# A change to a kernel

A Trainium2 kernel in raw Bass for eight cores. Each change is traced through the code before it is run; then its result is given, and at the end why.

## The inputs

From the reference program:

~~~python
kernel_name = 'mk_adaln_attn_ffn_d1_seqx_r4_4f79ca'
~~~

The reference program's inputs, by name, type and shape, before any split over the cores:

~~~text
x: float32 [8, 512, 256]
cond_256: float32 [8, 64]
L0_cond_Wq: float32 [256, 256]
L0_cond_Wk: float32 [256, 256]
L0_cond_Wv: float32 [256, 256]
L0_cond_Wo: float32 [256, 256]
L0_cond_g1w: float32 [256, 64]
L0_cond_g1b: float32 [256]
L0_cond_b1w: float32 [256, 64]
L0_cond_b1b: float32 [256]
L0_cond_g2w: float32 [256, 64]
L0_cond_g2b: float32 [256]
L0_cond_b2w: float32 [256, 64]
L0_cond_b2b: float32 [256]
L0_cond_gate_w: float32 [1024, 256]
L0_cond_hid_w: float32 [1024, 256]
L0_cond_out_w: float32 [256, 1024]
L0_attn_Wq: float32 [256, 256]
L0_attn_Wk: float32 [256, 256]
L0_attn_Wv: float32 [256, 256]
L0_attn_Wo: float32 [256, 256]
L0_attn_bo: float32 [256]
L0_cond2_q_right: float32 [4, 64]
L0_cond2_spectral_gate: float32 [1, 1, 1, 64]
L0_ffn_w_qr: float32 [4, 256]
L0_ffn_w_kvr: float32 [4, 256]
L0_ffn_w_q: float32 [4, 512, 256]
L0_ffn_w_kv: float32 [4, 1024, 256]
L0_ffn_w_out: float32 [4, 256, 512]
L0_ffn_null_kv: float32 [2, 4, 8, 1, 64]
L0_ffn_null_token: float32 [1, 1, 256]
~~~

## The kernel

This version passes the check below. Parts that the changes do not touch are left out, as marked.

~~~python
from contextlib import ExitStack
import numpy as np
import concourse.bass as bass
from concourse import mybir
F32 = mybir.dt.float32
F32R = mybir.dt.float32r
BF16 = mybir.dt.bfloat16
ALU = mybir.AluOpType
ACT = mybir.ActivationFunctionType
AX = mybir.AxisListType.X
P = 128
NCORES = 8
NB, L, D = 1, 512, 256
NT, ND = L // P, D // P
H, DH = 16, 16
# ... lines 16 to 55 left out
def phase_dense(nc, t, dr):
    with ExitStack() as ctx:
        ps, co, x1, lcol = t["ps"], t["co"], t["x1"], t["logits"]
        stack_q, x1T, rot = t["stack_q"], t["x1T"], t["rot"]
        NG = H // 4
        NPAIR = H // 2
        def kept(name, shape, dt=F32):
            return ctx.enter_context(nc.sbuf_tensor(name, shape, dt))
        def bank(k, n=1):
# ... lines 65 to 96 left out
        with ExitStack() as first:
            def early(name, shape, dt=F32):
                return first.enter_context(nc.sbuf_tensor(name, shape, dt))
            heads_t = early("heads_t", [P, NG // 2, L])
            wa = early("wa", [P, WA_N])
            stack_k = early("stack_k", [P, NPAIR, L], F32R)
# ... lines 103 to 163 left out
        s = {n: ctx.enter_context(nc.semaphore(n)) for n in (
            "x_loaded", "consts", "w_first", "w_rest", "raw_loaded", "wb_loaded", "setup_pool", "sel_loaded",
            "link", "squares", "norm_steps", "hn", "hn_act", "hTa_ps", "hTa_ready", "qk_ps", "hi_ready", "lo_ready",
            "sel_ps", "stack_ready", "v_ps", "va_ready", "s_ps", "smax", "m_ps", "mrow_ready", "mrow_back",
            "st_ps", "exp_done", "pv_done", "osb_ready", "last_osb", "den_ps", "shares_done", "turned_back",
# ... lines 169 to 186 left out
        STEPS = NT * NG
# ... lines 188 to 201 left out
        def weigh_bank(g, half):
            return 1 if half and g == NG - 1 else 6
        def half_cols(half):
            return slice(half * 2 * P, (half + 1) * 2 * P)
        def den_bank(g, half):
            return 4 if g == NG - 1 and half == 0 else 7
# ... lines 208 to 210 left out
        def _(sp):
# ... lines 212 to 225 left out
            for g in range(NG):
# ... lines 227 to 307 left out
        def _(act):
# ... lines 309 to 319 left out
            def stacked(pair):
                act.wait_ge(s["sel_ps"], pair + 1)
                act.activation(stack_q[:, pair, :], bank(SEL_BANKS[pair][0]), ACT.Copy).then_inc(s["stack_ready"], 1)
                act.activation(stack_k[:, pair, :], bank(SEL_BANKS[pair][1]), ACT.Identity, bias=const("minus"))\
                    .then_inc(s["stack_ready"], 1)
            def values_a(c):
                act.wait_ge(s["v_ps"], c + 1)
                if c == 0:
                    act.wait_ge(s["setup_pool"], 3)
                for odd in range(2):
                    act.activation(va[:, 2 * c:2 * c + 2, :, :].rearrange("p t (g o j) d -> p (t g) o j d", g=2, o=2)
                                   [:, :, odd, :, DH * odd:DH * odd + DH],
                                   bank(7).rearrange("p (t o j d) -> p t o j d", t=4, o=2, j=4)[:, :, odd, :, :],
                                   ACT.Copy).then_inc(s["va_ready"], 1)
            def maxima_row(g):
                act.wait_ge(s["m_ps"], g + 1)
                need(act, "mrow_back", 32 * g)
                act.activation(mrow[:, :], bank(maxima_bank(g))[0:4, :], ACT.Copy).then_inc(s["mrow_ready"], 1)
            def exps(h):
                step, b = h // 2, h % 2
                act.wait_ge(s["st_ps"], 2 * h + 2)
                if step >= 2 and b == 0:
                    act.wait_ge(s["pv_done"], step - 1)
                act.activation(p_t[:, step % 2, 2 * b:2 * b + 2, :], halves(bank(exp_banks(h), 2)), ACT.Exp, scale=0.25)\
                    .then_inc(s["exp_done"], 1)
            def heads_out(g):
                act.wait_ge(s["pv_done"], NT * (g + 1))
                act.activation(osb[:, g % 2, :], bank(6), ACT.Copy).then_inc(s["osb_ready"], 1)
            def last_heads_out():
                act.wait_ge(s["pv_done"], STEPS)
                act.wait_ge(s["den_ps"], 2)
                act.activation(osb[:, 1, half_cols(0)], bank(weigh_bank(NG - 1, 0))[:, half_cols(0)], ACT.Copy)\
                    .then_inc(s["osb_ready"], 1)
            def shares_back(half):
                act.wait_ge(s["turned_back"], half + 2)
                act.activation(heads_t[:, 1, half_cols(half)], bank(BACK_BANKS[1][half])[:, half_cols(half)], ACT.Copy)\
                    .then_inc(s["oT_ready"], 1)
            def gate_tanh(m):
                act.wait_ge(s["gate_ps"], m + 1)
                need(act, "tg2_ready", m - 1)
                act.activation(tg[:, m % 2, :], bank(2 + m % 2), ACT.Tanh, scale=0.5).then_inc(s["tg_ready"], 1)
            def gated_high(m):
                act.wait_ge(s["sg_done"], m + 1)
                need(act, "down_ps", m - 1)
                act.activation(gT_hi[:, m % 2, :], gT[:, m % 2, :], ACT.Copy).then_inc(s["g_hi"], 1)
            def turned(ps_name, base, out, ready):
                for d in range(ND):
                    act.wait_ge(s[ps_name], d + 1)
                    act.activation(out[:, d, :], bank(base + d), ACT.Copy).then_inc(s[ready], 1)
            def local_exp(v):
                act.wait_ge(s["lneg_ready"], v + 1)
                for u in range(2):
                    c = 2 * v + u
                    act.activation(lp[:, v, u, :], bank(2 + v % 2)[:, 2 * P * u:2 * P * u + 2 * P],
                                   ACT.Exp, bias=lneg[:, c:c + 1],
                                   accum_out=lden[:, c:c + 1]).then_inc(s["lexp"], 1)
            def local_back(v):
                act.wait_ge(s["lt_ps"], v + 1)
                act.activation(lpT[:, v, :, :, :], bank(v % 2).rearrange("p (u c n) -> p u c n", u=2, c=2),
                               ACT.Copy).then_inc(s["lt_ready"], 1)
            act.wait_ge(s["x_loaded"], 16)
            squares_of(0, x1, hn_a, ms)
            scaled(0, x1, hn_a, inv)
            act.wait_ge(s["hn"], 2)
            act.wait_ge(s["hTa_ps"], ND)
            act.activation(hT_a[:, 1, :], bank(5), ACT.Identity, scale=gb[:, 1:2], bias=gb[:, 3:4]).then_inc(s["hTa_ready"], 1)
            act.wait_ge(s["sel_loaded"], 16)
            for strip in (0, 2):
                act.activation(sel[:, strip, :, :], sel_raw, ACT.Copy, scale=const("strips")[:, strip:strip + 1])
            for o in range(3):
                high_part(o)
            stacked(0)
            high_part(3)
            stacked(1)
            values_a(0)
            stacked(2)
            values_a(1)
            for pair in range(3, 6):
                stacked(pair)
            maxima_row(0)
            for pair in range(6, NPAIR):
# ... lines 401 to 407 stand in the diff
            last_heads_out()
            shares_back(0)
            shares_back(1)
            act.wait_ge(s["xm_ready"], 1)
            squares_of(1, xm, hn_b, ms_b)
            scaled(1, xm, hn_b, inv_b)
            for d in range(ND):
                act.wait_ge(s["hTb_ps"], d + 1)
                if d:
                    act.wait_ge(s["hTb_ready"], 1)
                act.activation(hTb_hi[:, d, :], bank(d), ACT.Identity, scale=gb[:, 4 + d:5 + d],
                               bias=gb[:, 6 + d:7 + d]).then_inc(s["hTb_high"], 1)
            for m in range(NM):
                gate_tanh(m)
                if m:
                    gated_high(m - 1)
                if m == 2:
                    act.wait_ge(s["wall_loaded"], 16)
                    act.activation(t["nk_hi"][:, :, :], t["wall"][:, :, WC["nk"][0]:WC["nk"][1]], ACT.Copy)\
                        .then_inc(s["null_high"], 1)
            gated_high(NM - 1)
            act.wait_ge(s["hid_ps"], NM)
            for d in range(ND):
                act.wait_ge(s["down_ps"], NM + d)
                act.activation(hTb_hi[:, d, :], bank(6 + d), ACT.Copy).then_inc(s["yT_ready"], 1)
            act.wait_ge(s["nvw_ps"], 1)
            for g in range(G):
                act.activation(null_out[:, g, :], bank(0)[STRIP * g:STRIP * (g + 1), 0:D], ACT.Copy)\
                    .then_inc(s["nvw_steps"], 1)
            act.wait_ge(s["lqk_ps"], 1)
            act.activation(lqT[:, :], bank(2), ACT.Copy, scale=DH ** -0.5).then_inc(s["lqk_ready"], 1)
            def linear_keys(u):
                act.wait_ge(s["lin_ps"], u + 1)
                k_ps = bank(4 + u)[:, NLIN * DH:2 * NLIN * DH]
                if u == NT - 1:
                    act.activation(wc[:, :, :], bank(7)[:, ROUTING:ROUTING + 4 * G].rearrange("p (k n) -> p k n", k=ND), ACT.Copy)\
                        .then_inc(s["tables"], 1)
                act.activation(k_pos[:, u, :], k_ps, ACT.Relu)
                act.activation(k_e[:, u, :], k_ps, ACT.Relu, scale=-1.0).then_inc(s["k_parts"], 1)
                if u == NT - 1:
                    act.wait_ge(s["k_parts"], NT)
                    act.activation(k_e[:, :, :], k_e[:, :, :], ACT.Exp, scale=-1.0).then_inc(s["ke_ready"], 1)
            for u in range(NT):
                linear_keys(u)
            local_exp(0)
            local_exp(1)
            act.wait_ge(s["lin_read"], NT)
            act.activation(q_e[:, :, :], q_e[:, :, :], ACT.Exp).then_inc(s["qe_ready"], 1)
            local_exp(2)
            local_exp(3)
            for v in range(NV):
                if v == 2:
                    for a in range(2):
                        act.wait_ge(s["ql_ps"], a + 1)
                        act.activation(qlT[:, a, :], bank(4 + a)[0:LW, :], ACT.Copy).then_inc(s["ql_ready"], 1)
                local_back(v)
                if v + 4 < NV:
                    local_exp(v + 4)
            act.wait_ge(s["lo_ps"], 1)
            act.activation(locT[:, :], bank(5), ACT.Copy).then_inc(s["locT_ready"], 1)
            turned("x1T_ps", 4, x1T, "x1T_ready")
            act.wait_ge(s["lg_ps"], 1)
            act.activation(lcol[:, :, :], bank(2)[:, 0:NT * 2 * G].rearrange("p (t r) -> p t r", t=NT), ACT.Copy)
        @block.tensor
        def _(pe):
            def transposes(src, base, ready, each, done=0, second_half=None):
                for k in range(NT):
                    if second_half is None:
                        pe.wait_ge(s[each], k // 2 + 1)
                    else:
                        pe.wait_ge(s[(each, second_half)[k // 2]], done + k % 2 + 1)
                    for d in range(ND):
                        last = pe.transpose(bank(base + d)[:, k * P:(k + 1) * P],
                                            src[:, k, d * P:(d + 1) * P], ident)
                        if k == NT - 1:
                            last.then_inc(s[ready], 1)
            def keep_warm(n, b, idle=stack_k[:, 0, :]):
                for _ in range(n):
                    pe.matmul(bank(b), idle[:, 0:P], idle, start=True, stop=True)
            def project(o):
                for k in range(ND):
                    pe.wait_ge(s["hTa_ready"], ND)
                    last = pe.matmul(bank(QK_BANKS[o]), (wq, wk)[o % 2][:, k, (o // 2) * P:(o // 2 + 1) * P],
                                     hT_a[:, k, :], start=(k == 0), stop=(k == ND - 1))
                last.then_inc(s["qk_ps"], 1)
            def select(pair):
                m, strip = pair // 4, pair % 4
                pe.wait_ge(s["hi_ready"], 2 if pair < 2 else 4)
                pe.wait_ge(s["lo_ready"], 2 if pair < 2 else 4)
                if pair != 2:
                    need(pe, "stack_ready", 2 if pair == 1 else 2 * (pair - 1))
                for part, src in enumerate((qk_hi, qk_lo)):
                    for o in range(2):
                        at = (strip + 2 * o) % 4
                        rows = slice(64 * (at // 2), 64 * (at // 2) + 64)
                        last = pe.matmul(bank(SEL_BANKS[pair][o]), sel[rows, at, 2 * o + part, :],
                                         src[rows, 2 * m + o, :], start=(part == 0), stop=(part == 1))
                last.then_inc(s["sel_ps"], 1)
            def values_a(k):
                if k == 0:
                    pe.wait_ge(s["w_rest"], 48)
                if k == 2:
                    pe.wait_ge(s["va_ready"], 2)
                for d in range(ND):
                    last = pe.matmul(bank(7)[:, (k % 2) * D:(k % 2 + 1) * D], hT_a[:, d, k * P:(k + 1) * P], wv[:, d, :],
                                     start=(d == 0), stop=(d == ND - 1))
                if k % 2:
                    last.then_inc(s["v_ps"], 1)
            def scores(u):
                pair, c, e = unit(u)
                rows = slice(64 * e, 64 * e + 64)
                pe.wait_ge(s["stack_ready"], 2 * (pair + 1))
                if u == LEAD + 2:
                    pe.wait_ge(s["mrow_ready"], 1)
                elif u - 3 in M_AFTER:
                    pe.wait_ge(s["mrow_ready"], M_AFTER.index(u - 3) + 2)
                else:
                    need(pe, "smax", u - 1 if u - 1 in M_AFTER or u - 2 in M_AFTER else u - 2)
                pe.matmul(bank(score_bank(u)), stack_q[rows, pair, c * P:(c + 1) * P], stack_k[rows, pair, :],
                          start=True, stop=True).then_inc(s["s_ps"], 1)
            def maxima(g):
                if g == 0:
                    pe.wait_ge(s["smax"], 4 * NT)
                    pe.wait_ge(s["va_ready"], 4)
                else:
                    pe.wait_ge(s["smax"], max(4 * NT * (g + 1), M_AFTER[g - 1] - 1))
                for k in range(NT):
                    last = pe.transpose(bank(maxima_bank(g))[0:4, k * P:(k + 1) * P], mtok[:, k, 4 * g:4 * g + 4], ident)
                last.then_inc(s["m_ps"], 1)
            def scores_less_max(h):
                step, b = h // 2, h % 2
                g, kt = step // NT, step % NT
                if kt == 0 and b == 0:
                    pe.wait_ge(s["mrow_back"], 32 * (g + 1))
# ... lines 542 to 547 stand in the diff
                    pe.matmul(bank(exp_banks(h) + e), stack_k[rows, pair, kt * P:(kt + 1) * P],
                              stack_q[rows, pair, :], start=True, stop=True).then_inc(s["st_ps"], 1)
            def weigh(step, half):
                g, kt = step // NT, step % NT
                pe.wait_ge(s["exp_done"], 2 * step + 2)
                if kt == 0 and g and half == 0:
                    pe.wait_ge(s["osb_ready"], g)
                if step == STEPS - NT and half:
                    pe.wait_ge(s["smax"], UNITS)
                cols = half_cols(half)
                for j in range(4):
                    last = pe.matmul(bank(weigh_bank(g, half))[STRIP * j:STRIP * (j + 1), cols],
                                     va[:, kt, 4 * g + j, :], p_t[:, step % 2, j, cols],
                                     start=(kt == 0 and (half == 0 or g == NG - 1)), stop=(kt == NT - 1),
                                     skip_group_check=True)
                if half or step == STEPS - 1:
                    last.then_inc(s["pv_done"], 1)
            def turned_heads(g, tiles=range(NT)):
                half = tiles[0] // 2
                if half:
                    pe.wait_ge(s["last_osb"], 1)
                else:
                    pe.wait_ge(s["osb_ready"], g + 1)
                    need(pe, "shares_done", g)
                for k in tiles:
                    last = pe.transpose(bank(den_bank(g, half))[:, k * P:(k + 1) * P], osb[:, g % 2, k * P:(k + 1) * P], ident)
                last.then_inc(s["den_ps"], 1)
            def shares_back(pair, tiles=range(NT)):
                half = tiles[0] // 2
                if pair == 0:
                    pe.wait_ge(s["mrow_ready"], NG)
                pe.wait_ge(s["shares_done"], 2 + 2 * pair + half)
                for k in tiles:
                    last = pe.transpose(bank(BACK_BANKS[pair][half])[:, k * P:(k + 1) * P], shares_tok[:, pair, k, :], ident)
                last.then_inc(s["turned_back"], 1)
            def output_a(pair, tiles):
                pe.wait_ge(s["oT_ready"], 1 + pair * (1 + tiles[0] // 2))
                if pair == 0:
                    pe.wait_ge(s["w_rest"], 48)
                for k in tiles:
                    last = pe.matmul(bank(SUM_BANKS[k // 2])[:, (k % 2) * D:(k % 2 + 1) * D],
                                     heads_t[:, pair, k * P:(k + 1) * P], wo[:, pair, :],
                                     start=(pair == 0 and k % 2 == 0), stop=(pair == 1 and k % 2 == 1),
                                     skip_group_check=True)
                    if pair and k % 2:
                        last.then_inc(s["ao_ps"], 1)
            def routing_weights():
                pe.wait_ge(s["rot_ready"], 4 * ND)
                wr = const("wr").rearrange("p (k n) -> p k n", k=ND)
                for d in range(ND):
                    for k in range(ND):
                        last = pe.matmul(bank(7)[:, ROUTING + d * 2 * G:ROUTING + (d + 1) * 2 * G],
                                         rot_t[:, k, :, :].rearrange("p i c -> p (i c)")[:, d * P:(d + 1) * P],
                                         wr[:, k, :], start=False, stop=(k == ND - 1), skip_group_check=True)
                return last
            def high_products(out, weights, cols, k):
                for wt in weights:
                    pe.matmul(out, wt[:, k, cols], hTb_hi[:, k, :], start=(k == 0 and wt is weights[0]), stop=False)
            def low_products(out, weights, cols):
                for k in range(ND):
                    last = pe.matmul(out, weights[0][:, k, cols], hTb_lo[:, k, :], start=False, stop=(k == ND - 1))
                return last
            def gate_parts(m):
                cols = slice(m * P, (m + 1) * P)
                return (bank(2 + m % 2), (gate_hi, gate_lo), cols), (bank(4 + m % 2), (hid_hi, hid_lo), cols)
            def first_gate_hidden():
                pe.wait_ge(s["mlp_lo"], 3)
                for k in range(ND):
                    pe.wait_ge(s["hTb_high"], k + 1)
                    for m in range(2):
                        for part in gate_parts(m):
                            high_products(*part, k)
                pe.wait_ge(s["hTb_low"], ND)
                for m in range(2):
                    gate, hidden = gate_parts(m)
                    low_products(*gate).then_inc(s["gate_ps"], 1)
                    low_products(*hidden).then_inc(s["hid_ps"], 1)
            def gate_hidden(m):
                gate, hidden = gate_parts(m)
                need(pe, "tg2_ready", m - 1)
# ... lines 628 to 686 left out
                if v < 2:
                    pe.wait_ge(s["lv_ready"], 2)
                else:
                    pe.wait_ge(s["lt_ready"], v - 1)
                for u in range(2):
                    for c in range(0 if u or v % 4 > 1 else 1, 2):
                        last = pe.transpose(bank(v % 2)[:, (2 * u + c) * P:(2 * u + c + 1) * P],
                                            lp[:, v, u, c * P:(c + 1) * P], ident)
                last.then_inc(s["lt_ps"], 1)
            def contexts():
                pe.wait_ge(s["lv_ready"], 2)
                pe.wait_ge(s["kk_ready"], 1)
                for u in range(NU):
                    for a in range(2):
                        row = BLK * (u % 2)
                        c = (2 * (u // 4) + a) * LH * CW
                        last = pe.matmul(bank(4 + u % 4)[0:LW, c:c + LH * CW],
                                         k_e[row:row + BLK, u // 2, a * LW:(a + 1) * LW],
                                         vb[row:row + BLK, u // 2, NLOC + LH * a:NLOC + LH * (a + 1), 0:CW],
                                         start=True, stop=True)
                last.then_inc(s["ctx_ps"], 1)
            def linear_queries():
                pe.wait_ge(s["qn_ready"], 1)
                pe.wait_ge(s["ctx_read"], NU)
                for a in range(2):
                    for k in range(NT):
                        last = pe.transpose(bank(4 + a)[0:LW, k * P:(k + 1) * P],
                                            q_e[:, k, a * LW:(a + 1) * LW], ident)
                    last.then_inc(s["ql_ps"], 1)
            def linear_out():
                pe.wait_ge(s["ql_ready"], 2)
                pe.wait_ge(s["ctx_ready"], 1)
                for a in range(2):
                    for u in range(NU):
                        last = pe.matmul(bank(6 + a)[0:LW, BLK * (u + 1):BLK * (u + 2)],
                                         ctxn[:, 2 * u + a, :], qlT[:, a, BLK * (u + 1):BLK * (u + 2)],
                                         start=True, stop=True)
                    last.then_inc(s["lin_out_ps"], 1)
            def local_out():
                pe.wait_ge(s["ql_ready"], 2)
                for u in range(NT):
                    pe.wait_ge(s["lt_ready"], NV // 2 + 2 + 2 * (u // 2))
                    for c in ((0, 1) if u else (1,)):
                        for h in range(NLOC):
                            last = pe.matmul(bank(5)[STRIP * h:STRIP * (h + 1), u * P:(u + 1) * P],
                                             vb[:, u - 1 + c, h, :], lpT[:, local_half(h, u // 2), u % 2, c, :],
                                             start=(c == 0 or u == 0), stop=(c == 1))
                last.then_inc(s["lo_ps"], 1)
            def linear_to_output(tiles):
                pe.wait_ge(s["linT_ready"], 2)
                for k in tiles:
                    for a in range(2):
                        pe.matmul(bank(6 + k // 2)[:, (k % 2) * D:(k % 2 + 1) * D], linT[:, a, k * P:(k + 1) * P],
                                  bwo_lin[0:LW, a, :], start=(k % 2 == 0 and a == 0), stop=False,
                                  skip_group_check=True)
            def local_to_output():
                pe.wait_ge(s["locT_ready"], 1)
                for k in range(NT):
                    last = pe.matmul(bank(6 + k // 2)[:, (k % 2) * D:(k % 2 + 1) * D], locT[:, k * P:(k + 1) * P],
                                     bwo_loc, start=False, stop=(k % 2 == 1), skip_group_check=True)
                    if k % 2:
                        last.then_inc(s["y_ps"], 1)
            pe.wait_ge(s["setup_pool"], 1)
            def warm(n):
                for _ in range(n):
                    pe.matmul(bank(0)[:, 0:D], osb[:, 0, 0:P], osb[:, 0, 0:D], start=True, stop=True)
            warm(WARM)
            pe.wait_ge(s["consts"], 32)
            transposes(hn_a, 4, "hTa_ps", "hn", 0, "hn_act")
            warm(2)
            pe.wait_ge(s["w_first"], 16)
            for o in range(3):
                project(o)
            select(0)
            project(3)
            work = [((select, 1),), ((values_a, 0),), ((values_a, 1),), ((select, 2),), ((values_a, 2),),
                    ((values_a, 3), (select, 3)), ((select, 4),), ((select, 5),), ((maxima, 0),), ((select, 6),),
                    ((select, 7),), ()]
            for n, stages in enumerate(work):
                for u in range(2 * n, 2 * n + 2):
# ... lines 767 to 780 stand in the diff
                    if u in M_AFTER[:2]:
# ... lines 782 to 812 stand in the diff
            shares_back(1, range(2, NT))
            output_a(1, range(0, 2))
            output_a(1, range(2, NT))
            for c in range(2):
                pe.wait_ge(s["xm_ready"], c + 1)
                residual(range(2 * c, 2 * c + 2))
            pe.wait_ge(s["mlp_hi"], 3)
            idle = down_hi[:, 0:2, :].rearrange("p k n -> p (k n)")
            keep_warm(2, 5, idle)
            transposes(hn_b, 0, "hTb_ps", "hn", 2, "hn_act")
            first_gate_hidden()
            for m in range(2, NM):
                gate_hidden(m)
                down(m - 2)
            down(NM - 2)
            down(NM - 1)
            null_values()
            pe.wait_ge(s["wb_parts"], 2)
            def summed(out, products):
                for n, (x, wt) in enumerate(products):
                    last = pe.matmul(out, x, wt, start=(n == 0), stop=(n == len(products) - 1))
                return last
            for o, (hi, lo) in enumerate((blq, blk)):
                for k in range(ND):
                    pe.wait_ge(s["yT_ready"], k + 1)
                    for part in (hi, lo):
                        pe.matmul(bank(2 + o), part[:, k, :], hTb_hi[:, k, :],
                                  start=(k == 0 and part is hi), stop=False)
            for o, (hi, lo) in enumerate((blq, blk)):
                for k in range(ND):
                    pe.wait_ge(s["hTb_low"], ND + k + 1)
                    last = pe.matmul(bank(2 + o), hi[:, k, :], hTb_lo[:, k, :], start=False, stop=(k == ND - 1))
                last.then_inc(s["lqk_ps"], 1)
            def by_token(tile, weights):
                hi, lo = weights
                cols = slice(tile * P, (tile + 1) * P)
                return [pair for k in range(ND) for pair in ((hTb_hi[:, k, cols], hi[:, k, :]), (hTb_hi[:, k, cols], lo[:, k, :]),
                                                             (hTb_lo[:, k, cols], hi[:, k, :]))]
            def linear_parts(u):
                last = summed(bank(4 + u)[:, 0:2 * NLIN * DH], by_token(u, blin))
                if u == NT - 1:
                    last = routing_weights()
                last.then_inc(s["lin_ps"], 1)
            def values_b(c):
                if c == 0:
                    pe.wait_ge(s["nvw_steps"], G)
                for h in range(2):
                    last = summed(bank(c)[:, h * D:(h + 1) * D], by_token(2 * c + h, bwv))
                last.then_inc(s["lv_ps"], 1)
            for u in range(NT):
                linear_parts(u)
            local_scores(0)
            values_b(0)
            values_b(1)
            local_scores(1)
            contexts()
            for v in range(NV):
                local_transposes(v)
                if v in (1, 3):
                    local_scores(v // 2 + 2)
                if v == 2:
                    linear_queries()
                if v == 4:
                    linear_out()
            linear_to_output(range(0, 2))
            local_out()
            linear_to_output(range(2, NT))
            local_to_output()
            transposes(x1, 4, "x1T_ps", "x1_ready")
            keep_warm(5, 3, idle)
            for d in range(ND):
                pe.wait_ge(s["x1T_ready"], d + 1)
                pe.wait_ge(s["tables"], 1)
                for k in range(NT):
                    last = pe.matmul(bank(2)[:, 2 * G * k:2 * G * (k + 1)], x1T[:, d, k * P:(k + 1) * P],
                                     wc[:, d, :], start=(d == 0 and k == 0), stop=(d == ND - 1 and k == NT - 1),
                                     skip_group_check=True)
            last.then_inc(s["lg_ps"], 1)
        @block.vector
        def _(dve):
# ... lines 893 to 906 left out
            def maxima(u):
                pair, c, e = unit(u)
                column = 4 * (pair // 2) + 2 * e + pair % 2
                dve.wait_ge(s["s_ps"], u + 1)
                dve.tensor_reduce(mtok[:, c, column:column + 1], bank(score_bank(u)), AX, ALU.max).then_inc(s["smax"], 1)
            def last_maxima_row():
                dve.wait_ge(s["m_ps"], NG)
                dve.wait_ge(s["mrow_back"], 32 * (NG - 1))
                dve.tensor_copy(mrow[:, :], bank(maxima_bank(NG - 1))[0:4, :]).then_inc(s["mrow_ready"], 1)
# ... lines 916 to 919 left out
            def last_heads_out():
                dve.wait_ge(s["pv_done"], STEPS + 1)
                dve.wait_ge(s["den_ps"], 2)
                dve.tensor_copy(osb[:, 1, half_cols(1)], bank(weigh_bank(NG - 1, 1))[:, half_cols(1)]).then_inc(s["last_osb"], 1)
# ... lines 924 to 934 left out
            def shares_back():
                dve.wait_ge(s["turned_back"], 1)
                dve.tensor_copy(heads_t[:, 0, :], bank(BACK_BANKS[0][0])).then_inc(s["oT_ready"], 1)
# ... lines 938 to 1067 left out
            for u in range(LEAD):
                if u == 2:
                    low_part(3)
                maxima(u)
            for u in range(LEAD, UNITS):
                maxima(u)
# ... lines 1074 to 1079 left out
            shares_back()
# ... lines 1081 to 1163 left out
def phase_routed(nc, t, dr):
    with ExitStack() as ctx:
        def sb(name, shape, dt=F32):
            return ctx.enter_context(nc.sbuf_tensor(name, shape, dt))
        ps, co, x1, logits = t["ps"], t["co"], t["x1"], t["logits"]
# ... lines 1169 to 1219 left out
        def bank(k, n=1):
# ... lines 1221 to 1233 left out
        s = {n: ctx.enter_context(nc.semaphore("c_" + n)) for n in (
# ... lines 1235 to 1238 left out
            "kT_ready", "v_ready", "s_ps", "fneg_ready", "exp_done", "frec_link", "p_ready",
# ... lines 1240 to 1309 left out
        def _(act):
# ... lines 1311 to 1349 left out
            def exps(n, u):
# ... lines 1351 to 1354 left out
                for a in range(4):
                    h, c = 4 * (u % 2) + a, 4 * u + a
                    act.activation(p[:, u // 2, h, :],
                                   bank(2 * (u % 2) + a // 2)[:, (a % 2) * S1:(a % 2 + 1) * S1],
                                   ACT.Exp, bias=fneg[:, c:c + 1],
                                   accum_out=fden[:, c:c + 1]).then_inc(s["exp_done"], 1)
# ... lines 1361 to 1385 left out
            for n in range(G):
# ... lines 1387 to 1392 left out
                elif n:
# ... lines 1394 to 1431 left out
        def _(pe):
            def keep_warm(n, b):
                for _ in range(n):
                    pe.matmul(bank(b), w_hi[:, 0, 0:P], w_hi[:, 0, 0:BANK], start=True, stop=True)
# ... lines 1436 to 1518 left out
            def scores(n, u):
# ... lines 1520 to 1524 left out
                elif u == 1:
                    need(pe, "pT_ready", n * 4)
                else:
                    pe.wait_ge(s["exp_done"], n * 16 + 4 * (u - 1))
# ... lines 1529 to 1534 left out
            def to_keys(n, c, b):
                pe.wait_ge(s["p_ready"], n * 2 + c + 1 + (b if c and n == G - 1 else 0))
                pe.wait_ge(s["exp_done"], n * 16 + 12 + 4 * c)
# ... lines 1538 to 1552 left out
            def weigh(n):
                for c in range(2):
                    pe.wait_ge(s["pT_ready"], n * 4 + 3 + c)
                    if c == 0:
                        if n < G - 1:
                            pe.wait_ge(s["score_ready"], n + 2)
                        pe.wait_ge(s["v_ready"], n + 1)
                    else:
                        pe.wait_ge(s["v_ready"], n + 1 if n == G - 1 else n + 2)
                    for b in range(2):
                        for hh in range(2):
                            h = 2 * (2 * c + b) + hh
                            last = pe.matmul(bank(5 - c)[64 * hh:64 * hh + 64, b * NQ:(b + 1) * NQ],
                                             v[:, n % 2, h * FD:(h + 1) * FD], pT[:, h, :], start=True, stop=True)
                    last.then_inc(s["o_ps"], 1)
# ... lines 1568 to 1623 left out
            keep_warm(3, 1)
# ... lines 1625 to 1629 left out
            for n in range(G):
# ... lines 1631 to 1636 left out
                if not more:
# ... lines 1638 to 1650 left out
                    weigh(n)
# ... lines 1652 to 1683 left out
                weigh(n)
# ... lines 1685 to 1690 left out
        def _(dve):
# ... lines 1692 to 1738 left out
            def maxima(n, u):
                dve.wait_ge(s["s_ps"], n * 4 + u + 1)
                need(dve, "exp_done", n * 16 - 4 * (3 - u))
                dve.tensor_reduce(fneg[:, 4 * u:4 * u + 4].rearrange("p (a c) -> p a c", a=2),
                                  bank(2 * (u % 2), 2).rearrange("p (a n) -> p a n", a=2)[:, :, 0:2 * S1]
                                  .rearrange("p a (c n) -> p a c n", c=2), AX, ALU.max, negate=True)\
                    .then_inc(s["fneg_ready"], 1)
            def reciprocals(n, c):
                dve.wait_ge(s["exp_done"], n * 16 + 8 * c + 8)
# ... lines 1748 to 1750 left out
            def last_probabilities(b):
                n, heads = G - 1, slice(4 * b, 4 * b + 4)
                sums = slice(FH + 4 * b, FH + 4 * b + 4)
                dve.wait_ge(s["exp_done"], n * 16 + 12 + 4 * b)
# ... lines 1755 to 1816 left out
            for n in range(G):
                more = n + 1 < G
                maxima(n, 0)
                maxima(n, 1)
                if n == 1:
                    compare(7)
                if not more:
                    maxima(n, 2)
                    reciprocals(n, 0)
                    maxima(n, 3)
# ... lines 1827 to 1832 left out
                if more:
                    maxima(n, 2)
# ... lines 1835 to 1842 left out
                if more:
                    maxima(n, 3)
# ... lines 1845 to 1881 left out
        t["ps"] = ctx.enter_context(nc.psum_tensor("ps", [P, 8 * BANK], F32))
# ... lines 1883 to 1975 left out
~~~

## The check

Each version is built for the chip and then run in the instruction-level simulator with its race detector on. The run must end, and the outputs must be finite and agree with the reference within bounds. A version can fail by a data race, a semaphore race, a deadlock, NaN or inf, wrong values, a read of memory that it has not written, or a refusal by the build. The simulator fills memory that was never written with NaN and refuses most reads of bytes that still belong to an earlier tile. The race detector takes semaphore waits and drains, with what follows from them, as order. Queue order serves between TensorE's matmuls and transposes, except in the row-tile case below; on another engine it does not order a compute instruction's write after an earlier compute instruction's read, whatever the distance. It also counts as data races, when nothing orders them, two engines on one PSUM bank and 32-partition quadrant, reads included; two matmuls from different row tiles of one tiling mode into one bank and quadrant; and two Pool instructions in which different Q7 cores both read or both write the same 16 partitions, the cores being counted from each operand's start partition. A wait on an engine's compute instruction covers its earlier compute instructions. Most reads of SBUF or PSUM bytes last written under another tensor's name are refused, padding included.

## Change 1, to the kernel above

~~~diff
--- before.py
+++ after.py
@@ -401,7 +401,7 @@
                 stacked(pair)
             for h in range(2 * STEPS):
                 exps(h)
-                if h in (3, 11):
+                if h in (4, 12):
                     maxima_row(h // 8 + 1)
                 if h in (9, 17):
                     heads_out(h // 8 - 1)
@@ -542,6 +542,7 @@
                 need(pe, "exp_done", h - 1)
                 if h == 1:
                     pe.wait_ge(s["smax"], LEAD)
+                    pe.wait_ge(s["stack_ready"], 2 * NPAIR)
                 pair = 2 * g + b
                 for e in range(2):
                     rows = slice(64 * e, 64 * e + 64)
@@ -767,14 +768,16 @@
                     scores(u)
                 for stage, which in stages:
                     stage(which)
-            pe.wait_ge(s["stack_ready"], 2 * NPAIR)
+            pe.wait_ge(s["stack_ready"], 2 * NPAIR - 2)
             pe.wait_ge(s["va_ready"], 4)
+            keep_warm(2, 4)
             for u in range(LEAD, FIRST):
                 scores(u)
             for h in range(2):
                 scores_less_max(h)
                 scores(FIRST + 2 * h)
                 scores(FIRST + 2 * h + 1)
+                keep_warm(2, 6)
             def score_and_maxima(u):
                 if u < UNITS:
                     scores(u)
@@ -782,31 +785,30 @@
                         maxima(M_AFTER.index(u) + 1)
             for h in range(2 * STEPS):
                 u = FIRST + 4 + 2 * h
-                if h % 2 == 0:
-                    if h:
-                        weigh(h // 2 - 1, 1)
-                    if h + 2 < 2 * STEPS:
-                        scores_less_max(h + 2)
-                    score_and_maxima(u)
-                    score_and_maxima(u + 1)
-                    if h in (20, 22, 26):
-                        turned_heads(h // 3 - 6)
-                    if h == 24:
-                        shares_back(0)
-                    if h in (28, 30):
-                        output_a(0, [h // 2 - 14])
-                else:
-                    if h + 2 < 2 * STEPS:
-                        scores_less_max(h + 2)
-                    else:
-                        pe.wait_ge(s["exp_done"], h)
-                        output_a(0, range(2, NT))
-                    score_and_maxima(u)
-                    weigh(h // 2, 0)
-                    score_and_maxima(u + 1)
-                    if h == 17:
-                        maxima(NG - 1)
+                opens_group = h in (10, 18, 26)
+                if h < 2:
+                    keep_warm(2, 6)
+                elif not opens_group:
+                    weigh(h // 2 - 1, h % 2)
+                score_and_maxima(u)
+                score_and_maxima(u + 1)
+                if opens_group:
+                    weigh(h // 2 - 1, 0)
+                if h + 2 < 2 * STEPS:
+                    scores_less_max(h + 2)
+                if h == 17:
+                    maxima(NG - 1)
+                if h in (19, 21, 27):
+                    turned_heads(h // 3 - 6 if h < 27 else 2)
+                if h == 23:
+                    shares_back(0)
+                if h in (28, 30):
+                    output_a(0, [h // 2 - 14])
+            pe.wait_ge(s["exp_done"], 2 * STEPS - 1)
+            output_a(0, [2])
+            weigh(STEPS - 1, 0)
             weigh(STEPS - 1, 1)
+            output_a(0, [3])
             turned_heads(NG - 1, range(0, 2))
             turned_heads(NG - 1, range(2, NT))
             shares_back(1, range(0, 2))
~~~

### Trace

1. The hunks, in order.
 - ACT: `maxima_row(1)` and `maxima_row(2)` move from after exps 3 and 11 to after exps 4 and 12 (`mrow`, `mrow_ready`).
 - PE `scores_less_max`: `h == 1` gains a wait for `stack_ready` 16.
 - PE prologue: the `stack_ready` wait falls from 16 to 14. `keep_warm(2, 4)` is added before the `LEAD` to `FIRST` scores, and `keep_warm(2, 6)` after each of two opening trips.
 - PE loop: scores now precede `scores_less_max(h+2)`. `weigh` shifts by an iteration, with `opens_group` at 10, 18, 26. `turned_heads` runs at 19, 21, 27 and `shares_back(0)` at 23. Two more `keep_warm(2, 6)` run at h 0 and 1.
 - PE tail: `output_a(0, [2])`, both halves of `weigh(15)`, then `output_a(0, [3])`.

2. ACT hunk. `exps(4)` has step 2, b 0, so it waits `pv_done` 1, which `weigh(0, 1)` gives at loop h=3. It also needs `st_ps` 10, from `scores_less_max(4)` at the end of h=2. Can PE wait for `mrow_ready` 2 before that? That wait sits at unit `M_AFTER[0] + 3`. The values of `M_AFTER` are left out. `max(4 * NT * (g + 1), M_AFTER[g - 1] - 1)` suggests that a value exceeds 33, which puts the wait near h=3 and after `weigh(0, 1)`. No cycle is shown. `exps(12)` similarly needs `pv_done` 5 from `weigh(4, 1)` at h=11, and the next consumer is later.

3. P slots and PE/ACT progress. `exps(2k)` needs `pv_done` k-1. For k=3, h=6: `weigh(1, 1)` runs at h=5. Then `scores_less_max(8)` at h=6 needs `exp_done` 7, so exps 6 must finish, and nothing it needs is later. For h=12: exps 12 needs `pv_done` 5, given at h=11. For h=30: it needs 14, and `weigh(13, 1)` runs at h=29. Each weigh waits `exp_done` 2·step+2; `weigh(0, 0)` at h=2 waits 2. No cycle.

4. Group openings. h=10 runs `weigh(4, 0)`, which waits `osb_ready` 1. `heads_out(0)` follows exps 9 and waits `pv_done` 4, from `weigh(3, 1)` at h=9. At h=18, `heads_out(1)` needs 8, from h=17. At h=26, `osb_ready` 3 needs `pv_done` 12, given at h=25; the printed ACT loop does not make this copy, and its lines are left out. The start flag is on half 0 for groups 0 to 2, and half 0 is still issued first. Accumulation is intact.

5. `turned_heads(0)` at h=19 writes bank 7. Scores may have used 7, but `maxima(3)` at h=17 has waited `smax` 64, so all DVE score reads are finished. `shares_back(0)` still waits `mrow_ready` 4. `turned_heads(2)` at h=27 waits `osb_ready` 3 and `shares_done` 2. These close.

6. Tail. `exp_done` 31 precedes `output_a(0, [2])`, the same count as the old `exp_done` h with h=31. `weigh(15, 0)` gives `pv_done` 16 and half 1 gives 17, matching `STEPS` and `STEPS + 1`. `output_a(0, [3])` adds into a bank opened by k=2, in TensorE order.

7. Prologue. The work list has 12 entries of two units, so units 0 to 23 are scored and `LEAD` is 24. Scores wait `smax` u-2, so three banks rotate. Unit 26 waits only `mrow_ready` 1: its bank was the one of `maxima(0)`, which also waits `va_ready` 4, so that bank is 7. The rotation in the lead is therefore two banks kept afterwards plus a third, called L3, last used by unit 23.

8. Why does `h == 1` wait `smax` 24? It has force if the preceding scores wait less. Scores 25 waits 23 and scores 26 waits only `mrow_ready`. `maxima(NG - 1)` at h=17 requires units through 63 by `FIRST+4+35`, so `FIRST` is at least 24. With `FIRST` 24 or 25, PE knows only `smax` 23 after opening trip 0. With 26 or more it knows 25, and the wait would be redundant. `FIRST` is in left-out lines.

9. Bank 6 in trip 0: who reads it? The first case is that L3 is bank 6. DVE reads unit 23 there with `maxima(23)`, which raises `smax` to 24. `keep_warm(2, 6)` at h=0 precedes the `smax` 24 wait of `scores_less_max(1)`. With `FIRST` 24 or 25 nothing closes it.

10. The second case is that L3 is one of the exp banks of h=1, which is what the wait before that write suggests. With two score banks, L3 and bank 7 taken, the selections after pair 0 use the other four, bank 6 among them. Their waits alternate two sets: `select(7)` waits `stack_ready` 12, so pair 6 may still be unread while pair 7 is written, and the pairs have disjoint banks. After 14, pair 6's two banks are free and pair 7's are not. `scores_less_max(0)` writes two exp banks, and weigh bank 6 is separate from them. For that write to be safe its two banks must be pair 6's, which leaves bank 6 to pair 7. ACT `stacked(7)` may then be reading bank 6 while PE runs `keep_warm(2, 6)`.

11. Does another wait cover `stacked(7)` there? `mrow_back` 32 follows ACT's `maxima_row(0)`, which comes after `stacked(5)` and before `stacked(6)`. `smax` for units near 24 and the scores' own `stack_ready` waits (`2 * (pair + 1)`, for an early pair) do not reach 16. The new wait for 16 is inside `scores_less_max(1)`, after the first `keep_warm(2, 6)`. In the old code the wait for 16 stood in front of all of it. If instead bank 6 were pair 6's, `scores_less_max(0)` would touch a pair 7 bank equally early.

12. `keep_warm(2, 4)` has a similar exposure: it runs after 14 with no fresh `smax` wait. It is safe only if bank 4 is pair 6's. The Trainium skill's PSUM page says that engines sharing a bank and quadrant collide, reads included, whatever the columns, so discarded output gives no shelter.

13. Weighing. The semaphore counts, group flags and loop reordering hold as far as printed. The prologue relaxes an ordering and adds bank writes inside the relaxed window. Under the layouts that the waits imply, bank 6 is written while ACT's read for pair 7, or DVE's read of unit 23, is unordered. The bank tables are hidden, so some doubt stays. The forecast is a PSUM bank race at the first `keep_warm(2, 6)`.

Verdict before the run: it fails with a data race (chance of passing: 27 in 100).

### Result

The version failed with a data race.

~~~text
PsumBankConflict: PSUM bank conflict (core 0): PE WRITE(ps) and the earlier Activation READ(ps) both use PSUM bank 6, partitions 0-31, and nothing orders them: the earlier instruction is Activation instruction #31 and engine PE is only synchronized with Activation instructions through #30.
Prior Instruction I-220 : ACT Activation wait:S[sel_ps]>=8 out=[dt.float32r@stack_q_set+3584:[[4096, 128], [1, 512]]] in=[dt.float32@ps_set+3072:[[4096, 128], [1, 512]], 0, 1, 0] func=ActivationFunctionType.Copy  update:S[stack_ready]++1
Current Instruction I-662 :  PE Matmult out=[dt.float32@ps_set+3072:[[4096, 128], [1, 512]]] in=[dt.float32r@stack_k_set:[[4096, 128], [1, 512]], dt.float32r@stack_k_set:[[4096, 128], [1, 128]]] start_tensor_calc=True stop_tensor_calc=True tile_size=(128, 128) tile_position=(0, 0) 
~~~

## Trying a fix

Steps 10 and 11 found this. The message's Activation #31 is the `stack_q` half of `stacked(7)`: offset 3584 is 7 * 512, and 3072 is bank 6. I-662 is the first `keep_warm(2, 6)`, with PE synchronized only through #30. The wait for 16 must precede it.

~~~diff
--- before.py
+++ after.py
@@ -543,5 +543,4 @@
                 if h == 1:
                     pe.wait_ge(s["smax"], LEAD)
-                    pe.wait_ge(s["stack_ready"], 2 * NPAIR)
                 pair = 2 * g + b
                 for e in range(2):
@@ -778,4 +777,5 @@
                 scores(FIRST + 2 * h)
                 scores(FIRST + 2 * h + 1)
+                pe.wait_ge(s["stack_ready"], 2 * NPAIR)
                 keep_warm(2, 6)
             def score_and_maxima(u):
~~~

Both reads of `stacked(7)` now precede the first write of bank 6, and the moved wait still stands before `scores_less_max(1)`. `select(7)` is already issued, so ACT can reach 16 without later PE work and no cycle arises. The first score product and the early scores keep the wait for 14. The remaining risk is a hidden fault: bank 4 under `keep_warm(2, 4)`, whose table is left out, or the reordered loop. Neither outweighs the direct match. Chance of passing: 77 in 100.

The patched version passed the check.

The run confirms that the wait for 16 before `keep_warm(2, 6)` closes the reported race, and the check reports no second fault behind it; the patched version was not run on a chip. `select(7)` had already written bank 6 earlier; the write that the two reads now precede is that of the first `keep_warm(2, 6)`. The patch cures the fault and keeps the wait for 14 in front of `keep_warm(2, 4)` and the first products. It gives up only the overlap of the warm matmuls on bank 6 with `stacked(7)`. In the second trip the wait is already met.

## Why change 1 failed

The rule is in the check's text and the Trainium skill's PSUM page: two engines on one bank and quadrant collide, reads included. Before the change, the wait for `2 * NPAIR` stood in front of all the opening scores, and these lines held no warm matmul on bank 6. A chip could raise the collision error and give ACT wrong `stack_q` data if the accesses overlap; not run.

The trace in hindsight. The forecast was right. Steps 10 and 11 decided it. The result settles the layout doubt: bank 6 is `SEL_BANKS[7][0]`, read by ACT. Step 9's DVE read of unit 23 is not the reported pair, and the patched version adds no `smax` wait there. Step 12's doubt about `keep_warm(2, 4)` clears under this check, as the patched version keeps that line unchanged. Steps 7 to 10 inferred `LEAD` from the printed work list, and bounds on `FIRST` and parts of the bank tables from printed waits, because their definitions are left out; step 2 estimated `M_AFTER`. Step 4 is right that the printed ACT loop does not make the copy for `osb_ready` 3: the printed condition `if h in (9, 17):` with `heads_out(h // 8 - 1)` covers groups 0 and 1 only. The copy for group 2 is likely in lines that are left out.

To carry over. When a wait on a reader's semaphore is lowered and the full wait moved later, list every PSUM write between the two places, warm-up matmuls with discarded output included, and match each bank to the reads the lower count leaves uncovered. Match the reads between the two places likewise to what the uncovered instructions write.
